# A change to a kernel

A Trainium2 kernel in raw Bass. Each change is traced through the code before it is run; then its result is given, and at the end why.

## The inputs

From the reference program:

~~~python
kernel_name = 'mk_cond_resid_d1_seqx_r4_55f2ae'
~~~

The reference program's inputs, by name, type and shape:

~~~text
x: float32 [128, 64, 256]
cond_256: float32 [128, 64]
L0_cond_Wq: float32 [256, 256]
L0_cond_Wk: float32 [256, 256]
L0_cond_Wv: float32 [256, 256]
L0_cond_Wo: float32 [256, 256]
L0_cond_g1w: float32 [256, 64]
L0_cond_g1b: float32 [256]
L0_cond_b1w: float32 [256, 64]
L0_cond_b1b: float32 [256]
L0_cond_g2w: float32 [256, 64]
L0_cond_g2b: float32 [256]
L0_cond_b2w: float32 [256, 64]
L0_cond_b2b: float32 [256]
L0_cond_gate_w: float32 [1024, 256]
L0_cond_hid_w: float32 [1024, 256]
L0_cond_out_w: float32 [256, 1024]
~~~

## The kernel

This version passes the check below. Parts that the changes do not touch are left out, as marked.

~~~python
from contextlib import ExitStack
import concourse.bass as bass
from concourse import mybir
ALU = mybir.AluOpType
ACT = mybir.ActivationFunctionType
AX_X = mybir.AxisListType.X
F32 = mybir.dt.float32
F32R = mybir.dt.float32r
P = 128
B, L, D = 128, 64, 256
DT = 64
HEADS, DH = 16, 16
HID = 4 * D
EPS = 1e-6
SEQS = 8
TOK = SEQS * L
TILES = B // SEQS
BLK = TOK // P
CH = D // P
PAIRS = HEADS // 2
ROWS = 2 * DH
CHUNKS = HID // P
LAG = 2
VW = 2 * ROWS + 2
GATE, HIDDEN, Y, SCORE, TRANS, OUT, EXTRA = 0, 1, 2, 4, 5, 6, 7
def conditioned_block(nc, x, condT, WqT, WkT, WvT, WoT, g1wT, g1b, b1wT, b1b, g2wT, g2b, b2wT, b2b,
                      gateT, hidT, outT, consts, out):
    x_t = x.rearrange("(t k s) l c -> t (s l) k c", k=BLK, s=P // L)
    out_t = out.rearrange("(t k s) l c -> t (s l) k c", k=BLK, s=P // L)
    with ExitStack() as ctx:
        def sb(name, shape, dt=F32):
            return ctx.enter_context(nc.sbuf_tensor(name, shape, dt))
        def sem(name):
            return ctx.enter_context(nc.semaphore(name))
        ps = ctx.enter_context(nc.psum_tensor("ps", [P, 8, 512], F32))
        ident_mask = sb("ident_mask", [P, P + 2])
        ident = ident_mask[:, 0:P]
        raw = sb("raw", [P, 2, 2048])
        att_w_hi = sb("att_w_hi", [P, 4, CH, D], F32R)
        att_w_lo = sb("att_w_lo", [P, 4, CH, D], F32R)
        gate_w_hi = sb("gate_w_hi", [P, CH, HID], F32R)
# ... lines 42 to 44 left out
        out_w_hi = sb("out_w_hi", [P, CHUNKS, D], F32R)
        out_w_lo = sb("out_w_lo", [P, CHUNKS, D], F32R)
        cond_sb = sb("cond_sb", [DT, B])
        mod_w = sb("mod_w", [DT, 4, D])
        mod_bias = sb("mod_bias", [P, 4, CH])
        mod = sb("mod", [P, 4, CH, B])
        eps = sb("eps", [P, BLK])
# ... lines 52 to 57 left out
        xn1 = sb("xn1", [P, CH, TOK])
        xn1_hi = sb("xn1_hi", [P, CH, TOK], F32R)
        xn1_lo = sb("xn1_lo", [P, CH, TOK], F32R)
        q_masked = sb("q_masked", [P, CH, SEQS, 2, L])
        kT = sb("kT", [P, CH, TOK])
        values = sb("values", [P, BLK, PAIRS, VW])
        row_max = sb("row_max", [P, SEQS])
        shifted = sb("shifted", [P, TOK])
        probsT = sb("probsT", [P, 2, TOK])
        recip = sb("recip", [P, SEQS])
        att = sb("att", [P, SEQS, PAIRS, DH])
        attT_hi = sb("attT_hi", [P, 2, TOK], F32R)
        attT_lo = sb("attT_lo", [P, 2, TOK], F32R)
        x_res = sb("x_res", [P, BLK, D])
        x1 = sb("x1", [P, BLK, D])
        x_plus_x1 = sb("x_plus_x1", [P, BLK, D])
        ms2 = sb("ms2", [P, BLK])
        mse2 = sb("mse2", [P, BLK])
        inv2 = sb("inv2", [P, BLK])
        x_scaled2 = sb("x_scaled2", [P, BLK, D])
        xn2 = sb("xn2", [P, CH, TOK])
        xn2_hi = sb("xn2_hi", [P, CH, TOK], F32R)
        xn2_lo = sb("xn2_lo", [P, CH, TOK], F32R)
        tanh_g = sb("tanh_g", [P, TOK])
        silu2 = sb("silu2", [P, TOK])
        h = sb("h", [P, TOK])
        h_hi = sb("h_hi", [P, 2, TOK], F32R)
        h_lo = sb("h_lo", [P, 2, TOK], F32R)
        result = sb("result", [P, BLK, D])
        consts_in, mod_in, att_w_in, gate_w_in, hid_w_in, out_w_in = map(
            sem, ["consts_in", "mod_in", "att_w_in", "gate_w_in", "hid_w_in", "out_w_in"])
        w_hi_done, att_w_split, mlp_w_split = sem("w_hi_done"), sem("att_w_split"), sem("mlp_w_split")
        mod_mm, mod_done, powers_set, values_zeroed, values_set = map(
            sem, ["mod_mm", "mod_done", "powers_set", "values_zeroed", "values_set"])
        x_loaded, x_res_done, stored = sem("x_loaded"), sem("x_res_done"), sem("stored")
        ms1_done, mse1_done, inv1_done, scaled1 = map(sem, ["ms1_done", "mse1_done", "inv1_done", "scaled1"])
        xT1_done, gained1, xn1_done, xn1_hi_done, xn1_lo_done = map(
            sem, ["xT1_done", "gained1", "xn1_done", "xn1_hi_done", "xn1_lo_done"])
        q_mm, q_done, k_mm, k_done, v_mm, v_even, v_odd = map(
            sem, ["q_mm", "q_done", "k_mm", "k_done", "v_mm", "v_even", "v_odd"])
        score_mm, max_done, shift_done, shiftT_done, exp_done, pv_mm, recip_done, att_done = map(
            sem, ["score_mm", "max_done", "shift_done", "shiftT_done", "exp_done", "pv_mm", "recip_done", "att_done"])
        attT_mm, attT_hi_done, attT_lo_done, proj_mm, x1_done, sum_done = map(
            sem, ["attT_mm", "attT_hi_done", "attT_lo_done", "proj_mm", "x1_done", "sum_done"])
        ms2_done, mse2_done, inv2_done, scaled2 = map(sem, ["ms2_done", "mse2_done", "inv2_done", "scaled2"])
        xT2_done, gained2, xn2_done, xn2_hi_done, xn2_lo_done = map(
            sem, ["xT2_done", "gained2", "xn2_done", "xn2_hi_done", "xn2_lo_done"])
        gate_mm, hid_mm, tanh_done, silu_done, h_done, h_hi_done, h_lo_done, down_mm, result_done = map(
            sem, ["gate_mm", "hid_mm", "tanh_done", "silu_done", "h_done", "h_hi_done", "h_lo_done",
                  "down_mm", "result_done"])
        def wait(eng, semaphore, count):
            if not isinstance(count, int) or count > 0:
                eng.wait_ge(semaphore, count)
        def over_tiles(eng, iteration):
            iteration(0, attend=True, mlp=False, ahead=True)
            iteration(1, attend=True, mlp=True, ahead=True)
            with eng.Fori(2, TILES - 1) as t:
                iteration(t, attend=True, mlp=True, ahead=True)
            iteration(TILES - 1, attend=True, mlp=True, ahead=False)
            iteration(TILES, attend=False, mlp=True, ahead=False)
        block = ctx.enter_context(nc.Block())
        @block.sync
        def _(sp):
            sp.dma_start(x_in[:, :, :], x_t[0]).then_inc(x_loaded, 16)
            for m, w in enumerate((WqT, WkT, WvT, WoT)):
                sp.dma_start(raw[:, 0, m * CH * D:(m + 1) * CH * D].rearrange("p (c n) -> p c n", c=CH),
                             w.rearrange("(c p) n -> p c n", p=P)).then_inc(att_w_in, 16)
            sp.dma_start(raw[:, 1, :].rearrange("p (c n) -> p c n", c=CH),
                         gateT.rearrange("(c p) n -> p c n", p=P)).then_inc(gate_w_in, 16)
            sp.wait_ge(att_w_split, 1)
            sp.dma_start(raw[:, 0, :].rearrange("p (c n) -> p c n", c=CH),
                         hidT.rearrange("(c p) n -> p c n", p=P)).then_inc(hid_w_in, 16)
            sp.wait_ge(mlp_w_split, 1)
            sp.dma_start(raw[:, 1, :].rearrange("p (j n) -> p j n", j=CHUNKS),
                         outT.rearrange("(j p) n -> p j n", p=P)).then_inc(out_w_in, 16)
            def iteration(t, attend, mlp, ahead):
                if ahead:
                    sp.wait_ge(x_res_done, t + 1)
                    sp.wait_ge(scaled1, t + 1)
                    sp.dma_start(x_in[:, :, :], x_t[t + 1]).then_inc(x_loaded, 16)
                if mlp:
                    sp.wait_ge(result_done, 2 * t)
                    sp.dma_start(out_t[t - 1], result[:, :, :]).then_inc(stored, 16)
            over_tiles(sp, iteration)
            sp.wait_ge(stored, 16 * TILES)
# ... lines 143 to 207 left out
        def _(act):
# ... lines 209 to 216 left out
            def mean_squares(u, src, ready, counts, squares, transposed, ms, ms_done):
                wait(act, transposed, CH * u)
                for k in range(BLK):
                    if k % 2 == 0:
                        act.wait_ge(ready, counts[k // 2])
                    last = nc.scalar.activation(squares[:, k, :], src[:, k, :], ACT.Square, scale=float(D) ** -0.5,
                                                accum_out=ms[:, k:k + 1])
                last.then_inc(ms_done, 1)
# ... lines 225 to 228 left out
            def high_norm2(u, c):
                act.wait_ge(xn2_done, CH * u + c + 1)
                wait(act, hid_mm, CHUNKS * u)
                nc.scalar.copy(xn2_hi[:, c, :], xn2[:, c, :]).then_inc(xn2_hi_done, 1)
            def masked_q(u):
                wait(act, score_mm, PAIRS * u)
                for c in range(CH):
                    act.wait_ge(q_mm, CH * u + c + 1)
                    for head in range(2):
                        last = nc.scalar.activation(q_masked[:, c, :, head, :],
                                                    ps[:, GATE + c, :].rearrange("p (b q) -> p b q", q=L), ACT.Copy,
                                                    scale=ident_mask[:, P + head:P + head + 1])
                    last.then_inc(q_done, 1)
            def even_values(u, half):
                act.wait_ge(v_mm, 2 * u + half + 1)
                wait(act, pv_mm, PAIRS * u)
                if isinstance(u, int) and u == 0:
                    act.wait_ge(values_set, 2)
                nc.scalar.copy(values[0:L, 2 * half:2 * half + 2, :, 0:ROWS],
                               ps[0:L, GATE + half, :].rearrange("p (k n d) -> p k n d", k=2, d=ROWS)
                               ).then_inc(v_even, 1)
            def tanh(u, j):
                act.wait_ge(gate_mm, CHUNKS * u + j + 1)
                wait(act, silu_done, CHUNKS * u + j)
                nc.scalar.activation(tanh_g[:, :], ps[:, GATE, :], ACT.Tanh, scale=0.5).then_inc(tanh_done, 1)
            def high_hidden(u, j):
                act.wait_ge(h_done, CHUNKS * u + j + 1)
                wait(act, down_mm, CHUNKS * u + j - 1)
                nc.scalar.copy(h_hi[:, j % 2, :], h[:, :]).then_inc(h_hi_done, 1)
# ... lines 258 to 264 left out
            for c in range(CH):
                high_norm1(0, c)
            high_weights(1, gate_w_in, 16, gate_w_hi[:, :, :].rearrange("p c n -> p (c n)"), 1)
            masked_q(0)
            even_values(0, 0)
            def iteration(t, attend, mlp, ahead):
                for p in range(PAIRS):
                    if attend and p == 0:
                        even_values(t, 1)
                    if mlp and p >= LAG:
                        tanh(t - 1, p - LAG)
                    if attend:
# ... lines 277 to 294 left out
                        mean_squares(t + 1, x_in, x_loaded, (16 * t + 32, 16 * t + 32), x_scaled1, xT1_done,
                                     ms1, ms1_done)
                if mlp:
                    for j in range(PAIRS - LAG, CHUNKS):
                        tanh(t - 1, j)
                        high_hidden(t - 1, j)
                if attend:
                    for half in range(2):
                        act.wait_ge(attT_mm, 2 * t + half + 1)
                        wait(act, proj_mm, 2 * t)
                        nc.scalar.copy(
                            attT_hi[:, :, half * 256:half * 256 + 256].rearrange("p h (b q) -> p b h q", q=L),
                            ps[:, SCORE + half, :].rearrange("p (b h q) -> p b h q", h=2, q=L),
                        ).then_inc(attT_hi_done, 1)
                if ahead:
                    masked_q(t + 1)
                if attend:
                    mean_squares(t, x1, x1_done, (2 * t + 1, 2 * t + 2), x_scaled2, xT2_done, ms2, ms2_done)
                if ahead:
                    even_values(t + 1, 0)
            over_tiles(act, iteration)
        @block.vector
        def _(dve):
            def scale_rows(u, src, inv, inv_done, dst, transposed, scaled):
                dve.wait_ge(inv_done, u + 1)
                wait(dve, transposed, CH * u)
                for k in range(BLK):
                    last = nc.vector.tensor_scalar(dst[:, k, :], src[:, k, :], inv[:, k:k + 1], None, ALU.mult)
                last.then_inc(scaled, 1)
            def of_sequences(m, c, u):
                return mod[:, m, c, bass.ds(u * SEQS, SEQS)].unsqueeze(2).to_broadcast([P, SEQS, L])
            def gain(u, c, m, bank, transposed, xn, xn_lo_done, gained):
                dve.wait_ge(transposed, CH * u + c + 1)
                wait(dve, xn_lo_done, CH * u)
                nc.vector.tensor_tensor(xn[:, c, :].rearrange("p (b q) -> p b q", q=L),
                                        ps[:, bank, :].rearrange("p (b q) -> p b q", q=L),
                                        of_sequences(m, c, u), ALU.mult).then_inc(gained, 1)
            def add_shift(u, c, m, xn, gained, done):
                dve.wait_ge(gained, CH * u + c + 1)
                dst = xn[:, c, :].rearrange("p (b q) -> p b q", q=L)
                nc.vector.tensor_tensor(dst, dst, of_sequences(m, c, u), ALU.add).then_inc(done, 1)
            def copy_k(u):
                wait(dve, score_mm, PAIRS * u)
                for c in range(CH):
                    dve.wait_ge(k_mm, CH * u + c + 1)
                    nc.vector.tensor_copy(kT[:, c, :], ps[:, OUT + c, :]).then_inc(k_done, 1)
            def odd_values(u, half):
                dve.wait_ge(v_mm, 2 * u + half + 1)
                wait(dve, pv_mm, PAIRS * u)
                if isinstance(u, int) and u == 0:
                    dve.wait_ge(values_set, 2)
                nc.vector.tensor_copy(values[L:P, 2 * half:2 * half + 2, :, ROWS:2 * ROWS],
                                      ps[L:P, GATE + half, :].rearrange("p (k n d) -> p k n d", k=2, d=ROWS)
                                      ).then_inc(v_odd, 1)
            def reciprocals(t, p):
                dve.wait_ge(pv_mm, PAIRS * t + p + 1)
                sums = ps[:, OUT, 0:BLK * VW].rearrange("p (k n) -> p k n", n=VW)[:, :, VW - 2:VW]
                nc.vector.reciprocal(recip[:, :].rearrange("p (k s) -> p k s", s=2), sums).then_inc(recip_done, 1)
            def normalise(t, p):
                dve.wait_ge(recip_done, PAIRS * t + p + 1)
                wait(dve, attT_mm, 2 * t)
                for head in range(2):
                    rows = slice(head * L, head * L + L)
                    own = ps[rows, OUT, 0:BLK * VW].rearrange("p (k n) -> p k n", n=VW)[:, :, 0:2 * ROWS].rearrange(
                        "p k (s h d) -> p k s h d", s=2, h=2)[:, :, :, head, :]
                    last = nc.vector.tensor_tensor(
                        att[rows, :, p, :].rearrange("p (k s) d -> p k s d", s=2), own,
                        recip[rows, :].rearrange("p (k s) -> p k s", s=2).unsqueeze(3).to_broadcast([L, BLK, 2, DH]),
                        ALU.mult)
                last.then_inc(att_done, 1)
# ... lines 365 to 374 left out
                                        ALU.subtract).then_inc(shift_done, 1)
            def silu(u, j):
                dve.wait_ge(tanh_done, CHUNKS * u + j + 1)
                nc.vector.scalar_tensor_tensor(silu2[:, :], tanh_g[:, :], 1.0, ps[:, GATE, :],
                                               ALU.add, ALU.mult).then_inc(silu_done, 1)
            def hidden(u, j):
                dve.wait_ge(silu_done, CHUNKS * u + j + 1)
                dve.wait_ge(hid_mm, CHUNKS * u + j + 1)
                wait(dve, h_lo_done, CHUNKS * u + j)
                nc.vector.scalar_tensor_tensor(h[:, :], silu2[:, :], 0.5, ps[:, HIDDEN, :],
                                               ALU.mult, ALU.mult).then_inc(h_done, 1)
            scale_rows(0, x_in, inv1, inv1_done, x_scaled1, xT1_done, scaled1)
            dve.wait_ge(w_hi_done, 1)
# ... lines 388 to 398 left out
            for c in range(CH):
                gain(0, c, 0, SCORE + c, xT1_done, xn1, xn1_lo_done, gained1)
                add_shift(0, c, 1, xn1, gained1, xn1_done)
            copy_k(0)
            odd_values(0, 0)
            def iteration(t, attend, mlp, ahead):
                for p in range(PAIRS):
                    if ahead and p >= 6:
# ... lines 407 to 413 left out
                        normalise(t, p - 2)
                    if attend:
                        shift(t, p)
                    if mlp and p == 0:
                        scale_rows(t - 1, x1, inv2, inv2_done, x_scaled2, xT2_done, scaled2)
                    if attend and p == 0:
                        odd_values(t, 1)
                    if p == 1:
                        if mlp:
                            gain(t - 1, 0, 2, Y, xT2_done, xn2, xn2_lo_done, gained2)
# ... lines 424 to 436 left out
                if attend:
                    reciprocals(t, PAIRS - 2)
                    normalise(t, PAIRS - 2)
                for j in range(PAIRS - LAG, CHUNKS):
                    if attend and j == CHUNKS - 1:
                        reciprocals(t, PAIRS - 1)
                        normalise(t, PAIRS - 1)
                    if mlp:
                        silu(t - 1, j)
                        hidden(t - 1, j)
                if attend:
                    for half in range(2):
                        dve.wait_ge(attT_hi_done, 2 * t + half + 1)
# ... lines 450 to 454 left out
                                ps[:, SCORE + half, :].rearrange("p (b h q) -> p b h q", h=2, q=L)[:, :, head, :],
                                attT_hi[:, head, cols].bitcast(F32).rearrange("p (b q) -> p b q", q=L), ALU.subtract)
                        last.then_inc(attT_lo_done, 1)
                if ahead:
                    copy_k(t + 1)
                if mlp:
                    dve.wait_ge(down_mm, CHUNKS * t)
                    dve.wait_ge(sum_done, t)
                    wait(dve, stored, 16 * (t - 1))
                    for half in range(2):
                        nc.vector.tensor_tensor(result[:, 2 * half:2 * half + 2, :],
                                                ps[:, Y + half, :].rearrange("p (k n) -> p k n", k=2),
                                                x_plus_x1[:, 2 * half:2 * half + 2, :], ALU.add).then_inc(result_done, 1)
                if attend:
                    wait(dve, sum_done, t)
                    wait(dve, ms2_done, t)
                    dve.wait_ge(x_res_done, t + 1)
                    for half in range(2):
                        dve.wait_ge(proj_mm, 2 * t + half + 1)
                        nc.vector.tensor_tensor(x1[:, 2 * half:2 * half + 2, :],
                                                ps[:, Y + half, :].rearrange("p (k n) -> p k n", k=2),
                                                x_res[:, 2 * half:2 * half + 2, :], ALU.add).then_inc(x1_done, 1)
                if ahead:
                    odd_values(t + 1, 0)
            over_tiles(dve, iteration)
        @block.tensor
        def _(pe):
            def three_passes(dst, a_hi, a_lo, b_hi, b_lo, first, last, skip=False):
                nc.tensor.matmul(dst, a_hi, b_hi, start=first, stop=False, skip_group_check=skip)
                nc.tensor.matmul(dst, a_hi, b_lo, start=False, stop=False, skip_group_check=skip)
                return nc.tensor.matmul(dst, a_lo, b_hi, start=False, stop=last, skip_group_check=skip)
# ... lines 486 to 491 left out
            def channel_major(m, c, dst):
                for i in range(CH):
                    w = slice(c * P, (c + 1) * P)
                    last = three_passes(dst, att_w_hi[:, m, i, w], att_w_lo[:, m, i, w],
                                        xn1_hi[:, i, :], xn1_lo[:, i, :], i == 0, i == CH - 1)
                return last
            def project_q(u):
                pe.wait_ge(xn1_lo_done, CH * u + CH)
                for c in range(CH):
                    channel_major(0, c, ps[:, GATE + c, :]).then_inc(q_mm, 1)
            def project_k(u):
                for c in range(CH):
                    channel_major(1, c, ps[:, OUT + c, :]).then_inc(k_mm, 1)
            def project_v(u, half):
                pe.wait_ge(q_done, CH * u + half + 1)
                for k in (2 * half, 2 * half + 1):
                    tok = slice(k * P, (k + 1) * P)
                    for i in range(CH):
                        last = three_passes(ps[:, GATE + k // 2, (k % 2) * D:(k % 2) * D + D],
                                            xn1_hi[:, i, tok], xn1_lo[:, i, tok],
                                            att_w_hi[:, 2, i, :], att_w_lo[:, 2, i, :], i == 0, i == CH - 1)
                last.then_inc(v_mm, 1)
            def scores(t, p):
                wait(pe, shift_done, PAIRS * t + p)
                c, rows = p // 4, slice(ROWS * (p % 4), ROWS * (p % 4) + ROWS)
                for b in range(SEQS):
                    tok = slice(b * L, (b + 1) * L)
                    last = nc.tensor.matmul(ps[:, SCORE, tok], q_masked[rows, c, b, :, :].rearrange("p h q -> p (h q)"), kT[rows, c, tok],
                                            start=True, stop=True, tile_position=(ROWS * (p % 4), 0))
                last.then_inc(score_mm, 1)
            def transpose_shifted(t, p):
                pe.wait_ge(shift_done, PAIRS * t + p + 1)
# ... lines 524 to 527 left out
            def probs_values(t, p):
                pe.wait_ge(exp_done, PAIRS * t + p + 1)
                wait(pe, att_done, PAIRS * t + p)
                for k in range(BLK):
                    last = nc.tensor.matmul(ps[:, OUT, k * VW:(k + 1) * VW], probsT[:, p % 2, k * P:(k + 1) * P],
                                            values[:, k, p, :], start=True, stop=True)
                last.then_inc(pv_mm, 1)
            def gate_hidden(u, j):
                wait(pe, h_done, CHUNKS * u + j)
                w = slice(j * P, (j + 1) * P)
                for bank, hi, lo, done in ((GATE, gate_w_hi, gate_w_lo, gate_mm), (HIDDEN, hid_w_hi, hid_w_lo, hid_mm)):
                    for i in range(CH):
                        if j == 0 and bank == GATE:
                            pe.wait_ge(xn2_hi_done, CH * u + i + 1)
                        nc.tensor.matmul(ps[:, bank, :], hi[:, i, w], xn2_hi[:, i, :], start=i == 0, stop=False)
                        nc.tensor.matmul(ps[:, bank, :], lo[:, i, w], xn2_hi[:, i, :], start=False, stop=False)
                    for i in range(CH):
                        if j == 0 and bank == GATE:
                            pe.wait_ge(xn2_lo_done, CH * u + i + 1)
                        last = nc.tensor.matmul(ps[:, bank, :], hi[:, i, w], xn2_lo[:, i, :], start=False,
                                                stop=i == CH - 1)
                    last.then_inc(done, 1)
            def down(u, j):
                pe.wait_ge(h_lo_done, CHUNKS * u + j + 1)
                for k in range(BLK):
                    tok = slice(k * P, (k + 1) * P)
                    last = three_passes(ps[:, Y + k // 2, (k % 2) * D:(k % 2) * D + D],
                                        h_hi[:, j % 2, tok], h_lo[:, j % 2, tok],
                                        out_w_hi[:, j, :], out_w_lo[:, j, :],
                                        j == 0 and k % 2 == 0, j == CHUNKS - 1, skip=True)
                last.then_inc(down_mm, 1)
# ... lines 559 to 565 left out
            for c in range(CH):
                transpose_norm1(0, c, SCORE + c)
            pe.wait_ge(att_w_split, 1)
            project_q(0)
            project_k(0)
            project_v(0, 0)
            def iteration(t, attend, mlp, ahead):
                for p in range(PAIRS):
                    if attend:
                        if p == 0:
                            pe.wait_ge(q_done, CH * t + CH)
                            pe.wait_ge(k_done, CH * t + CH)
                        scores(t, p)
                    if attend and p == 0:
                        project_v(t, 1)
                    if mlp and p == 1:
                        pe.wait_ge(scaled2, t)
                        for c in range(CH):
                            for k in range(BLK):
                                last = nc.tensor.transpose(ps[:, Y + c, k * P:(k + 1) * P],
                                                           x_scaled2[:, k, c * P:(c + 1) * P], ident)
# ... lines 587 to 611 left out
                    down(t - 1, CHUNKS - 3)
                if attend:
                    probs_values(t, PAIRS - 1)
                if mlp:
                    gate_hidden(t - 1, CHUNKS - 1)
                    down(t - 1, CHUNKS - 2)
                if attend:
                    pe.wait_ge(att_done, PAIRS * t + PAIRS)
                    for half in range(2):
                        for b in range(SEQS // 2):
                            last = nc.tensor.transpose(
                                ps[:, SCORE + half, b * P:(b + 1) * P],
                                att[:, half * 4 + b, :, :].rearrange("p n d -> p (n d)"), ident)
                        last.then_inc(attT_mm, 1)
                if ahead:
                    pe.wait_ge(xn1_lo_done, CH * t + 2 * CH)
                    project_k(t + 1)
                if mlp:
                    down(t - 1, CHUNKS - 1)
                if ahead:
                    wait(pe, h_done, CHUNKS * t)
                    project_q(t + 1)
                if attend:
                    wait(pe, result_done, 2 * t)
                    for k in range(BLK):
                        tok = slice(k * P, (k + 1) * P)
                        pe.wait_ge(attT_lo_done, 2 * t + k // 2 + 1)
                        for head in range(2):
                            last = three_passes(ps[:, Y + k // 2, (k % 2) * D:(k % 2) * D + D],
                                                attT_hi[:, head, tok], attT_lo[:, head, tok],
                                                att_w_hi[:, 3, head, :], att_w_lo[:, 3, head, :], head == 0, head == 1)
                        if k % 2:
                            last.then_inc(proj_mm, 1)
                if ahead:
                    project_v(t + 1, 0)
            over_tiles(pe, iteration)
_NAMES = ["x", "condT", "WqT", "WkT", "WvT", "WoT", "g1wT", "g1b", "b1wT", "b1b", "g2wT", "g2b", "b2wT", "b2b",
          "gateT", "hidT", "outT", "consts"]
def kernel(**inputs):
# ... lines 651 to 666 left out
    for name in _NAMES:
        v = np.ascontiguousarray(laid[name])
        arrays[f"in_{name}"] = v
        args.append(nc.dram_tensor(f"in_{name}", v.shape, mybir.dt.from_np(v.dtype), kind="ExternalInput").ap())
    args.append(nc.dram_tensor("out_0", (B, L, D), F32, kind="ExternalOutput").ap())
# ... lines 672 to 675 left out
~~~

## The check

Each version is built for the chip and then run in the instruction-level simulator with its race detector on. The run must end, and the outputs must be finite and agree with the reference within bounds. A version can fail by a data race, a semaphore race, a deadlock, NaN or inf, wrong values, a read of memory that it has not written, or a refusal by the build. The simulator fills memory that was never written with NaN and refuses most reads of bytes that still belong to an earlier tile.

## Change 1, to the kernel above

~~~diff
--- before.py
+++ after.py
@@ -22,6 +22,9 @@
 CHUNKS = HID // P
 LAG = 2
 VW = 2 * ROWS + 2
+STACK = 3
+ROUNDS = PAIRS // CH
+FILL = 16 * 2 * STACK
 GATE, HIDDEN, Y, SCORE, TRANS, OUT, EXTRA = 0, 1, 2, 4, 5, 6, 7
 def conditioned_block(nc, x, condT, WqT, WkT, WvT, WoT, g1wT, g1b, b1wT, b1b, g2wT, g2b, b2wT, b2b,
                       gateT, hidT, outT, consts, out):
@@ -35,7 +38,8 @@
         ps = ctx.enter_context(nc.psum_tensor("ps", [P, 8, 512], F32))
         ident_mask = sb("ident_mask", [P, P + 2])
         ident = ident_mask[:, 0:P]
-        raw = sb("raw", [P, 2, 2048])
+        shared = sb("shared", [P, 4, BLK * D])
+        raw = shared[:, :, :].rearrange("p (a b) n -> p a (b n)", a=2)
         att_w_hi = sb("att_w_hi", [P, 4, CH, D], F32R)
         att_w_lo = sb("att_w_lo", [P, 4, CH, D], F32R)
         gate_w_hi = sb("gate_w_hi", [P, CH, HID], F32R)
@@ -45,7 +49,8 @@
         out_w_hi = sb("out_w_hi", [P, CHUNKS, D], F32R)
         out_w_lo = sb("out_w_lo", [P, CHUNKS, D], F32R)
         cond_sb = sb("cond_sb", [DT, B])
-        mod_w = sb("mod_w", [DT, 4, D])
+        result = sb("result", [P, BLK, D])
+        mod_w = result[0:DT, :, :]
         mod_bias = sb("mod_bias", [P, 4, CH])
         mod = sb("mod", [P, 4, CH, B])
         eps = sb("eps", [P, BLK])
@@ -58,8 +63,12 @@
         xn1 = sb("xn1", [P, CH, TOK])
         xn1_hi = sb("xn1_hi", [P, CH, TOK], F32R)
         xn1_lo = sb("xn1_lo", [P, CH, TOK], F32R)
-        q_masked = sb("q_masked", [P, CH, SEQS, 2, L])
-        kT = sb("kT", [P, CH, TOK])
+        q_hi = sb("q_hi", [P, CH, SEQS, 2, L], F32R)
+        q_lo = sb("q_lo", [P, CH, SEQS, 2, L], F32R)
+        k_hi = sb("k_hi", [P, CH, TOK], F32R)
+        k_lo = sb("k_lo", [P, CH, TOK], F32R)
+        q_stack = sb("q_stack", [STACK * ROWS, 2, CH, SEQS, 2 * L], F32R)
+        k_stack = sb("k_stack", [STACK * ROWS, 2, CH, TOK], F32R)
         values = sb("values", [P, BLK, PAIRS, VW])
         row_max = sb("row_max", [P, SEQS])
         shifted = sb("shifted", [P, TOK])
@@ -69,21 +78,19 @@
         attT_hi = sb("attT_hi", [P, 2, TOK], F32R)
         attT_lo = sb("attT_lo", [P, 2, TOK], F32R)
         x_res = sb("x_res", [P, BLK, D])
-        x1 = sb("x1", [P, BLK, D])
-        x_plus_x1 = sb("x_plus_x1", [P, BLK, D])
+        x1 = shared[:, 2, :].rearrange("p (k n) -> p k n", k=BLK)
+        x_plus_x1 = shared[:, 3, :].rearrange("p (k n) -> p k n", k=BLK)
         ms2 = sb("ms2", [P, BLK])
         mse2 = sb("mse2", [P, BLK])
         inv2 = sb("inv2", [P, BLK])
-        x_scaled2 = sb("x_scaled2", [P, BLK, D])
-        xn2 = sb("xn2", [P, CH, TOK])
+        x_scaled2 = shared[:, 0, :].rearrange("p (k n) -> p k n", k=BLK)
+        xn2 = shared[:, 1, :].rearrange("p (c n) -> p c n", c=CH)
         xn2_hi = sb("xn2_hi", [P, CH, TOK], F32R)
         xn2_lo = sb("xn2_lo", [P, CH, TOK], F32R)
-        tanh_g = sb("tanh_g", [P, TOK])
-        silu2 = sb("silu2", [P, TOK])
+        act_g = sb("act_g", [P, TOK])
         h = sb("h", [P, TOK])
         h_hi = sb("h_hi", [P, 2, TOK], F32R)
         h_lo = sb("h_lo", [P, 2, TOK], F32R)
-        result = sb("result", [P, BLK, D])
         consts_in, mod_in, att_w_in, gate_w_in, hid_w_in, out_w_in = map(
             sem, ["consts_in", "mod_in", "att_w_in", "gate_w_in", "hid_w_in", "out_w_in"])
         w_hi_done, att_w_split, mlp_w_split = sem("w_hi_done"), sem("att_w_split"), sem("mlp_w_split")
@@ -93,8 +100,9 @@
         ms1_done, mse1_done, inv1_done, scaled1 = map(sem, ["ms1_done", "mse1_done", "inv1_done", "scaled1"])
         xT1_done, gained1, xn1_done, xn1_hi_done, xn1_lo_done = map(
             sem, ["xT1_done", "gained1", "xn1_done", "xn1_hi_done", "xn1_lo_done"])
-        q_mm, q_done, k_mm, k_done, v_mm, v_even, v_odd = map(
-            sem, ["q_mm", "q_done", "k_mm", "k_done", "v_mm", "v_even", "v_odd"])
+        q_mm, q_hi_done, q_lo_done, k_mm, k_hi_done, k_lo_done, v_mm, v_even, v_odd = map(
+            sem, ["q_mm", "q_hi_done", "q_lo_done", "k_mm", "k_hi_done", "k_lo_done", "v_mm", "v_even", "v_odd"])
+        stacked = [sem("stacked_even"), sem("stacked_odd")]
         score_mm, max_done, shift_done, shiftT_done, exp_done, pv_mm, recip_done, att_done = map(
             sem, ["score_mm", "max_done", "shift_done", "shiftT_done", "exp_done", "pv_mm", "recip_done", "att_done"])
         attT_mm, attT_hi_done, attT_lo_done, proj_mm, x1_done, sum_done = map(
@@ -115,6 +123,8 @@
                 iteration(t, attend=True, mlp=True, ahead=True)
             iteration(TILES - 1, attend=True, mlp=True, ahead=False)
             iteration(TILES, attend=False, mlp=True, ahead=False)
+        def pair_of(p):
+            return (p % CH) * (PAIRS // CH) + p // CH
         block = ctx.enter_context(nc.Block())
         @block.sync
         def _(sp):
@@ -130,11 +140,33 @@
             sp.wait_ge(mlp_w_split, 1)
             sp.dma_start(raw[:, 1, :].rearrange("p (j n) -> p j n", j=CHUNKS),
                          outT.rearrange("(j p) n -> p j n", p=P)).then_inc(out_w_in, 16)
+            def stack(u, r):
+                if r < 2:
+                    sp.wait_ge(k_lo_done, CH * u + CH)
+                    sp.wait_ge(q_lo_done, CH * u + CH)
+                wait(sp, score_mm, PAIRS * u + CH * (r - 1))
+                rows = slice(ROWS * r, ROWS * r + ROWS)
+                for s, (q, k) in enumerate(((q_hi, k_hi), (q_hi, k_lo), (q_lo, k_hi))):
+                    to = slice(ROWS * s, ROWS * s + ROWS)
+                    sp.dma_start(q_stack[to, r % 2, :, :, :].rearrange("p c b n -> p c (b n)").bitcast(F32),
+                                 q[rows, :, :, :, :].rearrange("p c b h n -> p c (b h n)").bitcast(F32)
+                                 ).then_inc(stacked[r % 2], 16)
+                    sp.dma_start(k_stack[to, r % 2, :, :].bitcast(F32), k[rows, :, :].bitcast(F32)
+                                 ).then_inc(stacked[r % 2], 16)
+            stack(0, 0)
+            stack(0, 1)
             def iteration(t, attend, mlp, ahead):
+                if attend:
+                    stack(t, 2)
                 if ahead:
                     sp.wait_ge(x_res_done, t + 1)
                     sp.wait_ge(scaled1, t + 1)
                     sp.dma_start(x_in[:, :, :], x_t[t + 1]).then_inc(x_loaded, 16)
+                if attend:
+                    stack(t, 3)
+                if ahead:
+                    stack(t + 1, 0)
+                    stack(t + 1, 1)
                 if mlp:
                     sp.wait_ge(result_done, 2 * t)
                     sp.dma_start(out_t[t - 1], result[:, :, :]).then_inc(stored, 16)
@@ -230,15 +262,21 @@
                 act.wait_ge(xn2_done, CH * u + c + 1)
                 wait(act, hid_mm, CHUNKS * u)
                 nc.scalar.copy(xn2_hi[:, c, :], xn2[:, c, :]).then_inc(xn2_hi_done, 1)
-            def masked_q(u):
-                wait(act, score_mm, PAIRS * u)
+            def high_k(u):
+                for c in range(CH):
+                    act.wait_ge(k_mm, CH * u + c + 1)
+                    if c == 0:
+                        wait(act, stacked[0], 2 * FILL * u)
+                        wait(act, stacked[1], 2 * FILL * u)
+                    nc.scalar.copy(k_hi[:, c, :], ps[:, SCORE + c, :]).then_inc(k_hi_done, 1)
+            def high_q(u):
                 for c in range(CH):
                     act.wait_ge(q_mm, CH * u + c + 1)
                     for head in range(2):
-                        last = nc.scalar.activation(q_masked[:, c, :, head, :],
-                                                    ps[:, GATE + c, :].rearrange("p (b q) -> p b q", q=L), ACT.Copy,
+                        last = nc.scalar.activation(q_hi[:, c, :, head, :],
+                                                    ps[:, OUT + c, :].rearrange("p (b q) -> p b q", q=L), ACT.Copy,
                                                     scale=ident_mask[:, P + head:P + head + 1])
-                    last.then_inc(q_done, 1)
+                    last.then_inc(q_hi_done, 1)
             def even_values(u, half):
                 act.wait_ge(v_mm, 2 * u + half + 1)
                 wait(act, pv_mm, PAIRS * u)
@@ -249,8 +287,8 @@
                                ).then_inc(v_even, 1)
             def tanh(u, j):
                 act.wait_ge(gate_mm, CHUNKS * u + j + 1)
-                wait(act, silu_done, CHUNKS * u + j)
-                nc.scalar.activation(tanh_g[:, :], ps[:, GATE, :], ACT.Tanh, scale=0.5).then_inc(tanh_done, 1)
+                wait(act, h_done, CHUNKS * u + j)
+                nc.scalar.activation(act_g[:, :], ps[:, GATE, :], ACT.Tanh, scale=0.5).then_inc(tanh_done, 1)
             def high_hidden(u, j):
                 act.wait_ge(h_done, CHUNKS * u + j + 1)
                 wait(act, down_mm, CHUNKS * u + j - 1)
@@ -265,12 +303,12 @@
             for c in range(CH):
                 high_norm1(0, c)
             high_weights(1, gate_w_in, 16, gate_w_hi[:, :, :].rearrange("p c n -> p (c n)"), 1)
-            masked_q(0)
-            even_values(0, 0)
+            high_k(0)
+            high_q(0)
+            for half in range(2):
+                even_values(0, half)
             def iteration(t, attend, mlp, ahead):
                 for p in range(PAIRS):
-                    if attend and p == 0:
-                        even_values(t, 1)
                     if mlp and p >= LAG:
                         tanh(t - 1, p - LAG)
                     if attend:
@@ -295,9 +333,11 @@
                         mean_squares(t + 1, x_in, x_loaded, (16 * t + 32, 16 * t + 32), x_scaled1, xT1_done,
                                      ms1, ms1_done)
                 if mlp:
-                    for j in range(PAIRS - LAG, CHUNKS):
-                        tanh(t - 1, j)
-                        high_hidden(t - 1, j)
+                    tanh(t - 1, CHUNKS - 2)
+                    high_hidden(t - 1, CHUNKS - 2)
+                if ahead:
+                    high_k(t + 1)
+                    high_q(t + 1)
                 if attend:
                     for half in range(2):
                         act.wait_ge(attT_mm, 2 * t + half + 1)
@@ -306,12 +346,14 @@
                             attT_hi[:, :, half * 256:half * 256 + 256].rearrange("p h (b q) -> p b h q", q=L),
                             ps[:, SCORE + half, :].rearrange("p (b h q) -> p b h q", h=2, q=L),
                         ).then_inc(attT_hi_done, 1)
-                if ahead:
-                    masked_q(t + 1)
+                if mlp:
+                    tanh(t - 1, CHUNKS - 1)
+                    high_hidden(t - 1, CHUNKS - 1)
                 if attend:
                     mean_squares(t, x1, x1_done, (2 * t + 1, 2 * t + 2), x_scaled2, xT2_done, ms2, ms2_done)
                 if ahead:
-                    even_values(t + 1, 0)
+                    for half in range(2):
+                        even_values(t + 1, half)
             over_tiles(act, iteration)
         @block.vector
         def _(dve):
@@ -333,11 +375,20 @@
                 dve.wait_ge(gained, CH * u + c + 1)
                 dst = xn[:, c, :].rearrange("p (b q) -> p b q", q=L)
                 nc.vector.tensor_tensor(dst, dst, of_sequences(m, c, u), ALU.add).then_inc(done, 1)
-            def copy_k(u):
-                wait(dve, score_mm, PAIRS * u)
+            def low_k(u):
                 for c in range(CH):
-                    dve.wait_ge(k_mm, CH * u + c + 1)
-                    nc.vector.tensor_copy(kT[:, c, :], ps[:, OUT + c, :]).then_inc(k_done, 1)
+                    dve.wait_ge(k_hi_done, CH * u + c + 1)
+                    nc.vector.tensor_tensor(k_lo[:, c, :], ps[:, SCORE + c, :], k_hi[:, c, :].bitcast(F32),
+                                            ALU.subtract).then_inc(k_lo_done, 1)
+            def low_q(u):
+                for c in range(CH):
+                    dve.wait_ge(q_hi_done, CH * u + c + 1)
+                    for head in range(2):
+                        last = nc.vector.scalar_tensor_tensor(
+                            q_lo[:, c, :, head, :], ps[:, OUT + c, :].rearrange("p (b q) -> p b q", q=L),
+                            ident_mask[:, P + head:P + head + 1], q_hi[:, c, :, head, :].bitcast(F32),
+                            ALU.mult, ALU.subtract)
+                    last.then_inc(q_lo_done, 1)
             def odd_values(u, half):
                 dve.wait_ge(v_mm, 2 * u + half + 1)
                 wait(dve, pv_mm, PAIRS * u)
@@ -358,7 +409,7 @@
                     own = ps[rows, OUT, 0:BLK * VW].rearrange("p (k n) -> p k n", n=VW)[:, :, 0:2 * ROWS].rearrange(
                         "p k (s h d) -> p k s h d", s=2, h=2)[:, :, :, head, :]
                     last = nc.vector.tensor_tensor(
-                        att[rows, :, p, :].rearrange("p (k s) d -> p k s d", s=2), own,
+                        att[rows, :, pair_of(p), :].rearrange("p (k s) d -> p k s d", s=2), own,
                         recip[rows, :].rearrange("p (k s) -> p k s", s=2).unsqueeze(3).to_broadcast([L, BLK, 2, DH]),
                         ALU.mult)
                 last.then_inc(att_done, 1)
@@ -375,13 +426,13 @@
                                         ALU.subtract).then_inc(shift_done, 1)
             def silu(u, j):
                 dve.wait_ge(tanh_done, CHUNKS * u + j + 1)
-                nc.vector.scalar_tensor_tensor(silu2[:, :], tanh_g[:, :], 1.0, ps[:, GATE, :],
+                nc.vector.scalar_tensor_tensor(act_g[:, :], act_g[:, :], 1.0, ps[:, GATE, :],
                                                ALU.add, ALU.mult).then_inc(silu_done, 1)
             def hidden(u, j):
                 dve.wait_ge(silu_done, CHUNKS * u + j + 1)
                 dve.wait_ge(hid_mm, CHUNKS * u + j + 1)
                 wait(dve, h_lo_done, CHUNKS * u + j)
-                nc.vector.scalar_tensor_tensor(h[:, :], silu2[:, :], 0.5, ps[:, HIDDEN, :],
+                nc.vector.scalar_tensor_tensor(h[:, :], act_g[:, :], 0.5, ps[:, HIDDEN, :],
                                                ALU.mult, ALU.mult).then_inc(h_done, 1)
             scale_rows(0, x_in, inv1, inv1_done, x_scaled1, xT1_done, scaled1)
             dve.wait_ge(w_hi_done, 1)
@@ -399,8 +450,11 @@
             for c in range(CH):
                 gain(0, c, 0, SCORE + c, xT1_done, xn1, xn1_lo_done, gained1)
                 add_shift(0, c, 1, xn1, gained1, xn1_done)
-            copy_k(0)
-            odd_values(0, 0)
+            dve.wait_ge(consts_in, 16)
+            low_k(0)
+            low_q(0)
+            for half in range(2):
+                odd_values(0, half)
             def iteration(t, attend, mlp, ahead):
                 for p in range(PAIRS):
                     if ahead and p >= 6:
@@ -414,10 +468,6 @@
                         normalise(t, p - 2)
                     if attend:
                         shift(t, p)
-                    if mlp and p == 0:
-                        scale_rows(t - 1, x1, inv2, inv2_done, x_scaled2, xT2_done, scaled2)
-                    if attend and p == 0:
-                        odd_values(t, 1)
                     if p == 1:
                         if mlp:
                             gain(t - 1, 0, 2, Y, xT2_done, xn2, xn2_lo_done, gained2)
@@ -437,13 +487,15 @@
                 if attend:
                     reciprocals(t, PAIRS - 2)
                     normalise(t, PAIRS - 2)
-                for j in range(PAIRS - LAG, CHUNKS):
-                    if attend and j == CHUNKS - 1:
-                        reciprocals(t, PAIRS - 1)
-                        normalise(t, PAIRS - 1)
-                    if mlp:
-                        silu(t - 1, j)
-                        hidden(t - 1, j)
+                if mlp:
+                    silu(t - 1, CHUNKS - 2)
+                    hidden(t - 1, CHUNKS - 2)
+                if attend:
+                    reciprocals(t, PAIRS - 1)
+                    normalise(t, PAIRS - 1)
+                if ahead:
+                    low_k(t + 1)
+                    low_q(t + 1)
                 if attend:
                     for half in range(2):
                         dve.wait_ge(attT_hi_done, 2 * t + half + 1)
@@ -455,8 +507,20 @@
                                 ps[:, SCORE + half, :].rearrange("p (b h q) -> p b h q", h=2, q=L)[:, :, head, :],
                                 attT_hi[:, head, cols].bitcast(F32).rearrange("p (b q) -> p b q", q=L), ALU.subtract)
                         last.then_inc(attT_lo_done, 1)
-                if ahead:
-                    copy_k(t + 1)
+                if mlp:
+                    silu(t - 1, CHUNKS - 1)
+                    hidden(t - 1, CHUNKS - 1)
+                if attend:
+                    wait(dve, sum_done, t)
+                    wait(dve, ms2_done, t)
+                    if isinstance(t, int) and t == 0:
+                        dve.wait_ge(mlp_w_split, 3)
+                    dve.wait_ge(x_res_done, t + 1)
+                    for half in range(2):
+                        dve.wait_ge(proj_mm, 2 * t + half + 1)
+                        nc.vector.tensor_tensor(x1[:, 2 * half:2 * half + 2, :],
+                                                ps[:, OUT + half, :].rearrange("p (k n) -> p k n", k=2),
+                                                x_res[:, 2 * half:2 * half + 2, :], ALU.add).then_inc(x1_done, 1)
                 if mlp:
                     dve.wait_ge(down_mm, CHUNKS * t)
                     dve.wait_ge(sum_done, t)
@@ -465,17 +529,12 @@
                         nc.vector.tensor_tensor(result[:, 2 * half:2 * half + 2, :],
                                                 ps[:, Y + half, :].rearrange("p (k n) -> p k n", k=2),
                                                 x_plus_x1[:, 2 * half:2 * half + 2, :], ALU.add).then_inc(result_done, 1)
-                if attend:
-                    wait(dve, sum_done, t)
-                    wait(dve, ms2_done, t)
-                    dve.wait_ge(x_res_done, t + 1)
-                    for half in range(2):
-                        dve.wait_ge(proj_mm, 2 * t + half + 1)
-                        nc.vector.tensor_tensor(x1[:, 2 * half:2 * half + 2, :],
-                                                ps[:, Y + half, :].rearrange("p (k n) -> p k n", k=2),
-                                                x_res[:, 2 * half:2 * half + 2, :], ALU.add).then_inc(x1_done, 1)
                 if ahead:
                     odd_values(t + 1, 0)
+                if attend:
+                    scale_rows(t, x1, inv2, inv2_done, x_scaled2, xT2_done, scaled2)
+                if ahead:
+                    odd_values(t + 1, 1)
             over_tiles(dve, iteration)
         @block.tensor
         def _(pe):
@@ -495,15 +554,16 @@
                     last = three_passes(dst, att_w_hi[:, m, i, w], att_w_lo[:, m, i, w],
                                         xn1_hi[:, i, :], xn1_lo[:, i, :], i == 0, i == CH - 1)
                 return last
-            def project_q(u):
+            def project_k(u):
                 pe.wait_ge(xn1_lo_done, CH * u + CH)
                 for c in range(CH):
-                    channel_major(0, c, ps[:, GATE + c, :]).then_inc(q_mm, 1)
-            def project_k(u):
+                    channel_major(1, c, ps[:, SCORE + c, :]).then_inc(k_mm, 1)
+            def project_q(u):
+                wait(pe, att_done, PAIRS * u)
                 for c in range(CH):
-                    channel_major(1, c, ps[:, OUT + c, :]).then_inc(k_mm, 1)
+                    channel_major(0, c, ps[:, OUT + c, :]).then_inc(q_mm, 1)
             def project_v(u, half):
-                pe.wait_ge(q_done, CH * u + half + 1)
+                wait(pe, h_done, CHUNKS * (u - 1))
                 for k in (2 * half, 2 * half + 1):
                     tok = slice(k * P, (k + 1) * P)
                     for i in range(CH):
@@ -512,12 +572,14 @@
                                             att_w_hi[:, 2, i, :], att_w_lo[:, 2, i, :], i == 0, i == CH - 1)
                 last.then_inc(v_mm, 1)
             def scores(t, p):
+                r, c = p // CH, p % CH
+                if c == 0:
+                    pe.wait_ge(stacked[r % 2], FILL * (2 * t + r // 2 + 1))
                 wait(pe, shift_done, PAIRS * t + p)
-                c, rows = p // 4, slice(ROWS * (p % 4), ROWS * (p % 4) + ROWS)
                 for b in range(SEQS):
                     tok = slice(b * L, (b + 1) * L)
-                    last = nc.tensor.matmul(ps[:, SCORE, tok], q_masked[rows, c, b, :, :].rearrange("p h q -> p (h q)"), kT[rows, c, tok],
-                                            start=True, stop=True, tile_position=(ROWS * (p % 4), 0))
+                    last = nc.tensor.matmul(ps[:, SCORE, tok], q_stack[:, r % 2, c, b, :], k_stack[:, r % 2, c, tok],
+                                            start=True, stop=True)
                 last.then_inc(score_mm, 1)
             def transpose_shifted(t, p):
                 pe.wait_ge(shift_done, PAIRS * t + p + 1)
@@ -530,7 +592,7 @@
                 wait(pe, att_done, PAIRS * t + p)
                 for k in range(BLK):
                     last = nc.tensor.matmul(ps[:, OUT, k * VW:(k + 1) * VW], probsT[:, p % 2, k * P:(k + 1) * P],
-                                            values[:, k, p, :], start=True, stop=True)
+                                            values[:, k, pair_of(p), :], start=True, stop=True)
                 last.then_inc(pv_mm, 1)
             def gate_hidden(u, j):
                 wait(pe, h_done, CHUNKS * u + j)
@@ -566,20 +628,17 @@
             for c in range(CH):
                 transpose_norm1(0, c, SCORE + c)
             pe.wait_ge(att_w_split, 1)
+            project_k(0)
             project_q(0)
-            project_k(0)
-            project_v(0, 0)
+            for half in range(2):
+                project_v(0, half)
             def iteration(t, attend, mlp, ahead):
                 for p in range(PAIRS):
                     if attend:
-                        if p == 0:
-                            pe.wait_ge(q_done, CH * t + CH)
-                            pe.wait_ge(k_done, CH * t + CH)
                         scores(t, p)
-                    if attend and p == 0:
-                        project_v(t, 1)
-                    if mlp and p == 1:
+                    if mlp and p == 0:
                         pe.wait_ge(scaled2, t)
+                        wait(pe, result_done, 2 * (t - 1))
                         for c in range(CH):
                             for k in range(BLK):
                                 last = nc.tensor.transpose(ps[:, Y + c, k * P:(k + 1) * P],
@@ -612,38 +671,39 @@
                     down(t - 1, CHUNKS - 3)
                 if attend:
                     probs_values(t, PAIRS - 1)
-                if mlp:
-                    gate_hidden(t - 1, CHUNKS - 1)
-                    down(t - 1, CHUNKS - 2)
+                if ahead:
+                    project_k(t + 1)
+                    project_q(t + 1)
                 if attend:
                     pe.wait_ge(att_done, PAIRS * t + PAIRS)
+                    if ahead:
+                        pe.wait_ge(k_lo_done, CH * t + 2 * CH)
                     for half in range(2):
                         for b in range(SEQS // 2):
                             last = nc.tensor.transpose(
                                 ps[:, SCORE + half, b * P:(b + 1) * P],
                                 att[:, half * 4 + b, :, :].rearrange("p n d -> p (n d)"), ident)
                         last.then_inc(attT_mm, 1)
-                if ahead:
-                    pe.wait_ge(xn1_lo_done, CH * t + 2 * CH)
-                    project_k(t + 1)
-                if mlp:
-                    down(t - 1, CHUNKS - 1)
-                if ahead:
-                    wait(pe, h_done, CHUNKS * t)
-                    project_q(t + 1)
-                if attend:
-                    wait(pe, result_done, 2 * t)
+                if mlp:
+                    gate_hidden(t - 1, CHUNKS - 1)
+                if attend:
+                    if ahead:
+                        pe.wait_ge(q_lo_done, CH * t + 2 * CH)
                     for k in range(BLK):
                         tok = slice(k * P, (k + 1) * P)
                         pe.wait_ge(attT_lo_done, 2 * t + k // 2 + 1)
                         for head in range(2):
-                            last = three_passes(ps[:, Y + k // 2, (k % 2) * D:(k % 2) * D + D],
+                            last = three_passes(ps[:, OUT + k // 2, (k % 2) * D:(k % 2) * D + D],
                                                 attT_hi[:, head, tok], attT_lo[:, head, tok],
                                                 att_w_hi[:, 3, head, :], att_w_lo[:, 3, head, :], head == 0, head == 1)
                         if k % 2:
                             last.then_inc(proj_mm, 1)
-                if ahead:
-                    project_v(t + 1, 0)
+                if mlp:
+                    down(t - 1, CHUNKS - 2)
+                    down(t - 1, CHUNKS - 1)
+                if ahead:
+                    for half in range(2):
+                        project_v(t + 1, half)
             over_tiles(pe, iteration)
 _NAMES = ["x", "condT", "WqT", "WkT", "WvT", "WoT", "g1wT", "g1b", "b1wT", "b1b", "g2wT", "g2b", "b2wT", "b2b",
           "gateT", "hidT", "outT", "consts"]
~~~

### Trace

1. The diff, in order.
- Constants `STACK = 3`, `ROUNDS`, `FILL = 96`.
- `shared` holds `raw`; `x_scaled2`, `xn2`, `x1` and `x_plus_x1` are its quarters 0, 1, 2, 3. `mod_w` becomes rows 0-63 of `result`.
- `q_hi/q_lo/k_hi/k_lo` replace `q_masked/kT`; `q_stack/k_stack` are new; `act_g` replaces `tanh_g` and `silu2`.
- Semaphores `q_hi_done`, `q_lo_done`, `k_hi_done`, `k_lo_done`, `stacked[2]`; new `pair_of`.
- SP: `stack` DMAs between the loads and stores.
- ACT: `high_k`, `high_q`, tail reordered, `tanh` waits on `h_done`.
- DVE: `low_k`, `low_q`; x1 comes before result; `scale_rows(t)` moves to the tail.
- PE: K in banks 4,5; Q in 6,7; V in 0,1; output projection in 6,7; 96-row scores; xn2 transposes at p=0.

2. Space. The old printed tensors, taking the unseen names as `x_in`, `x_scaled1`, `gate_w_lo`, the two `hid_w` and small vectors, come to about 198,104 B a partition. Removed: 16,384 (four aliases), 4,096 (`mod_w`), 2,048. Added: 8,192 (q), 4,096 (k), 16,384 (`q_stack`), 8,192 (`k_stack`). Net +14,336 gives about 212,440 B. The Trainium skill's SBUF page gives about 208 KiB usable, 212,992 B. About 400 B remain, and padding small vectors to 32 B costs under 200 B. It fits, narrowly, with some lines unseen.

3. Does `stack` fill what `scores` reads? Per round there are 3 slots × 2 DMAs × 16 = 96 = `FILL`. Rounds 0 and 2 use `stacked[0]`, 1 and 3 `stacked[1]`. `scores` waits `FILL * (2 * t + r // 2 + 1)`: tile 0 waits 96, 96, 192, 192; tile 5, r=2 waits 96·12 = 1152, exactly five full tiles plus two fills. Could increments of two fills mix? Round 2 waits `score_mm` 8u+2, reached only after round 0's wait for 96 passed; round 0 of u+1 waits 8u+6, after round 2 was consumed. The same waits free the slot before it is overwritten. One fill per semaphore is in flight at a time, and each wait asks the full count.

4. Contents. The products are hi·hi, hi·lo, lo·hi over 32 rows each. Round r with c covers channels c·128 + 32r, pair 4c + r; `pair_of(p)` = (p%2)·4 + p//2 agrees for p = 0, 1, 5, 7 (0, 4, 6, 7), in both `values` and `att`. The matmul has K = 96 from partition 0, stationary 128 columns, moving 64, output 64 fp32 in bank 4. The DMAs bitcast both sides to F32, so no cast on the SP queue. `low_q` has one PSUM tensor, one SBUF tensor and a pointer scalar, legal on VectorE. Whether the builder objects to a DMA-written F32R operand, the Trainium skill does not say.

5. Are `q_hi/k_hi` overwritten while DMAs read them? `high_k(u)` waits both `stacked` at 192u, all of tile u-1's DMAs; `high_q` follows it on strict-FIFO ACT, and the low parts follow by `k_hi_done`/`q_hi_done`. Ordered.

6. Banks 4,5. `project_k(t+1)` follows `probs_values(t, 7)`, which waits `exp_done` 8t+8, behind the shifts. attT transposes wait `k_lo_done` 2t+4, so ACT's and DVE's K reads are over. The next scores come after `attT_lo_done` for both halves. Closed.

7. Banks 6,7. `project_q(t+1)` waits `att_done` 8t+8. The projection waits `q_lo_done`. Is x1's read of bank 6 finished before `probs_values(t+1, 0)`? Its `att_done` wait does not say so, but `exp_done` follows `shift(t+1, 0)`, which follows x1 on the FIFO DVE. Bank 6 and bank 7 are read half by half behind `proj_mm`, so PE writes 7 while DVE reads 6.

8. Banks 0-3. `project_v(t+1)` waits `h_done` 8t: every `silu`/`hidden` of tile t-1. Even values read partitions 0-63, odd ones 64-127: different quadrants. p=0 transposes into banks 2,3 in iteration t wait `result_done` 2(t-1), covering the last result read. The waits on `v_even`/`v_odd` lie in left-out PE lines.

9. Aliases. x1 at t=0 waits `mlp_w_split` 3, the last raw split; ACT's squares into `x_scaled2` wait `x1_done`; xn2 follows later still. `result` is first written in iteration 1, after the modulation matmuls. `act_g`: tanh(j+1) waits `h_done`, so `hidden(j)` has read it.

10. Deadlock in the tail, t=5, tile 4's MLP. DVE: hidden 6, normalise 7, low_k, low_q, attT_lo, hidden 7, x1, result. ACT: tanh 6, high_hidden 6, high_k, high_q, attT_hi, tanh 7. PE: K, Q, attT, gate 7, projection, down 6, down 7, V. Normalise 7 needs pv 7, already issued; hidden 7 needs gate 7, issued after attT; down 7 needs hidden 7; V follows. `scale_rows` waits `inv2_done`, fed by mean_squares after x1. No cycle. The last iteration, t=16, skips all attend parts, and its transposes wait `scaled2` 16, reached at t=15.

11. SP in order: `stack(0, 0)` now sits behind `mlp_w_split` 1. Would the gate split need scores? ACT issues the high gate part before `high_k(0)`; the low part is in left-out code. The added DVE wait on 3 points to another engine doing it. The x load before `stack(t, 3)` needs `x_res_done` t+1, also unseen, with its printed consumer at the tail.

12. x1(t) now precedes result(t-1) on DVE. Result reads `x_plus_x1`, and the sum for tile t rewrites it after `x1_done`. Does the sum wait `result_done` 2t? Formerly DVE order alone gave that, unless the left-out lines hold such a wait. The sum's lines are left out; the printed lines can neither show the wait nor its absence. This stays an open risk, not a finding.

13. Weighing: no printed line breaks an order, count or layout. The riskiest access is the rewriting of `q_stack` slots, closed by `wait(sp, score_mm, PAIRS * u + CH * (r - 1))`. The residue is the unseen sum (a race if unguarded), the tight space and the unseen gate split. The forecast is that it passes.

Verdict before the run: it passes the check (chance of passing: 66 in 100).

### Result

The version passed the check.

## Why change 1 passed

A near version was refused by the build:

~~~text
ValueError: only gpsimd can initiate dmas that cast (dtypes that differ, or float32r to float32r), but attempted to cast in_=AP(tensor=SBTensorHandle(name='q_hi', shape=VecI64([128, 2, 8, 2, 64]), dtype=dt.float32r, base_partition=0, manual_sbuf_range=None, manual_base_name=None, donated_from=None), offset=0, ap=[[2048, 32], [1024, 2], [1, 1024]], const_val=None, runtime_checks=(), dep_tracking_offset=None) to out=AP(tensor=SBTensorHandle(name='q_stack', shape=VecI64([96, 2, 2, 8, 128]), dtype=dt.float32r, base_partition=0, manual_sbuf_range=None, manual_base_name=None, donated_from=None), offset=0, ap=[[4096, 32], [1024, 2], [1, 1024]], const_val=None, runtime_checks=(), dep_tracking_offset [cut]
~~~

From that version to this one:

~~~diff
--- before.py
+++ after.py
@@ -149,8 +149,9 @@
                 for s, (q, k) in enumerate(((q_hi, k_hi), (q_hi, k_lo), (q_lo, k_hi))):
                     to = slice(ROWS * s, ROWS * s + ROWS)
-                    sp.dma_start(q_stack[to, r % 2, :, :, :].rearrange("p c b n -> p c (b n)"),
-                                 q[rows, :, :, :, :].rearrange("p c b h n -> p c (b h n)")
+                    sp.dma_start(q_stack[to, r % 2, :, :, :].rearrange("p c b n -> p c (b n)").bitcast(F32),
+                                 q[rows, :, :, :, :].rearrange("p c b h n -> p c (b h n)").bitcast(F32)
                                  ).then_inc(stacked[r % 2], 16)
-                    sp.dma_start(k_stack[to, r % 2, :, :], k[rows, :, :]).then_inc(stacked[r % 2], 16)
+                    sp.dma_start(k_stack[to, r % 2, :, :].bitcast(F32), k[rows, :, :].bitcast(F32)
+                                 ).then_inc(stacked[r % 2], 16)
             stack(0, 0)
             stack(0, 1)
~~~

The place most open to failure is `stack`, which copies `float32r` tiles into `float32r` tiles from the SP queue. The rule is in the message: "only gpsimd can initiate dmas that cast (dtypes that differ, or float32r to float32r)". The Trainium skill's DMA page agrees: a float32r source is read as float32, so a float32r destination always casts, and casting is for SWDGE only.

The near version passed `q_stack[to, r % 2, :, :, :]` and `q[rows, ...]` without `.bitcast(F32)`. The message names `q_hi` with pattern `[[2048, 32], [1024, 2], [1, 1024]]` going to `q_stack`, which is the first copy of a fill. The `k_stack` copy had the same form, though the build stopped before naming it. In this version both sides of both copies carry `.bitcast(F32)`. The bytes are unchanged, both dtypes are plain float32, and nothing casts on SP.

The other risk is refilling a slot. `wait(sp, score_mm, PAIRS * u + CH * (r - 1))` holds round 2 until scores 0 and 1 are done, and round 0 of the next tile until 8u+6. `pe.wait_ge(stacked[r % 2], FILL * (2 * t + r // 2 + 1))` asks for all six copies, 96 per fill. No chip run is shown.

The trace in hindsight. The forecast was right. Step 4 decided it: "bitcast both sides to F32, so no cast on the SP queue" is the exact difference from the refused version.

Steps 3 and 5 recount: 96 per fill, 1152 at t=5, 192u. Step 2's 198,104 + 14,336 = 212,440 B recounts, with the unseen tensors assumed.

Step 8's place for the `v_even`/`v_odd` waits, step 11's gate split and step 12's sum rest on left-out lines. Step 12's "Formerly DVE order alone gave that" is a guess. The pass settles that the space suffices, that the `F32R` stacks are accepted, and, in the simulator, that the sum on `x_plus_x1` shows no race.

To carry over. When a change adds a DMA on the SP queue between `float32r` tiles, check that both sides are viewed as plain float32, since equal `float32r` dtypes still count as a cast, which only gpsimd may issue.
